# A change to a kernel

A Trainium2 kernel in raw Bass for eight cores. Each change is traced through the code before it is run; then its result is given, and at the end why.

## The inputs

From the reference program:

~~~python
kernel_name = 'mk_seq_postln_d1_jaxref_2048_572356'
def setup_inputs(seed: int = 0):
    np.random.seed(seed)
    _w = jnp.asarray
    def _L0_attn_setup():
        import jax, jax.numpy as jnp
        import numpy as np
        D_MODEL = 2048
        NHEAD = 16
        LN_EPS = 1e-05
        key = jax.random.key(seed)
        ks = jax.random.split(key, 6)
        scale = 1.0 / np.sqrt(D_MODEL)
        return {'x': jax.random.normal(ks[0], (4, 4096, D_MODEL), dtype=jnp.float32), 'Wq': jax.random.normal(ks[1], (D_MODEL, D_MODEL), dtype=jnp.float32) * scale, 'Wv': jax.random.normal(ks[2], (D_MODEL, D_MODEL), dtype=jnp.float32) * scale, 'Wg': jax.random.normal(ks[3], (D_MODEL, D_MODEL), dtype=jnp.float32) * scale, 'Wo': jax.random.normal(ks[4], (D_MODEL, D_MODEL), dtype=jnp.float32) * scale, 'beta': jnp.full((NHEAD,), -0.2, dtype=jnp.float32), 'ln_g': jnp.ones((D_MODEL,), dtype=jnp.float32), 'ln_b': jnp.zeros((D_MODEL,), dtype=jnp.float32)}
    _L0_attn_in = _L0_attn_setup()
    def _L0_ffn_setup():
        import jax, jax.numpy as jnp
        import numpy as np
        HIDDEN = 2048
        INTER = 8192
        BATCH, LOCAL_SEQ = (2, 4096)
        key = jax.random.key(seed)
        k1, k2, k3 = jax.random.split(key, 3)
        h_shard = jax.random.normal(k1, (BATCH, LOCAL_SEQ, HIDDEN), dtype=jnp.float32)
        w_gate_up = jax.random.normal(k2, (2 * INTER, HIDDEN), dtype=jnp.float32) * 0.02
        w_down = jax.random.normal(k3, (HIDDEN, INTER), dtype=jnp.float32) * 0.02
        return {'h_shard': h_shard, 'w_gate_up': w_gate_up, 'w_down': w_down}
    _L0_ffn_in = _L0_ffn_setup()
    _d = {
        "L0_attn_x": _L0_attn_in["x"],
        "L0_attn_Wq": _L0_attn_in["Wq"],
        "L0_attn_Wv": _L0_attn_in["Wv"],
        "L0_attn_Wg": _L0_attn_in["Wg"],
        "L0_attn_Wo": _L0_attn_in["Wo"],
        "L0_attn_beta": _L0_attn_in["beta"],
        "L0_attn_ln_g": _L0_attn_in["ln_g"],
        "L0_attn_ln_b": _L0_attn_in["ln_b"],
        "L0_ffn_w_gate_up": _L0_ffn_in["w_gate_up"],
        "L0_ffn_w_down": _L0_ffn_in["w_down"],
    }
    _x0 = _d["L0_attn_x"]
    _d["L0_attn_x"] = jax.random.normal(jax.random.fold_in(jax.random.key(seed), 1), (4, 2048, 2048), dtype=_x0.dtype)
    del _x0
    return _d
~~~

## The kernel

This version passes the check below. Parts that the changes do not touch are left out, as marked.

~~~python
import contextlib
import numpy as np
import concourse.bass as bass
import concourse.mybir as mybir
from concourse.bass_utils import run_bass_kernel_spmd
F32 = mybir.dt.float32
BF16 = mybir.dt.bfloat16
AF = mybir.ActivationFunctionType
ALU = mybir.AluOpType
AX = mybir.AxisListType
AP = bass.AP
D = 2048
TOK = 1024
INTER = 8192
H = 16
KT = D // 128
NCH = TOK // 128
NT = 512
NPAIR = INTER // 128
WP = 8
NW = NPAIR // WP
EPS = 1e-5
NWARM = 14
NPAN = 3 * KT - 12
RING = 8
GURING = 4
KB = 1024
BLOCKS = [(0, 2), (2, 7), (7, 16)]
SIDE0 = [[], [(2, 3), (3, 5), (5, 7)], [(7, 9), (9, 11), (11, 13), (13, 15), (15, 16)]]
PANELS = [4, 2, 1]
def sum_count(b, side, g):
    return g // 2 + 1 + 4 * side if b == 0 else 12 + 24 * (b - 1) + 8 * side + g + 1
def bank_of(g):
    return g % 6
def panel_slot(i):
    return i % RING
def panel_count(i):
    return i // RING + 1
def unit_of(u):
    return (u % 4, u // 4) if u < 8 else (u // 2, u % 2)
def pair_done(j):
    return 4 + j + 1 if j < 4 else 2 * j + 2
def last_pieces(ci):
    whole = [(n * 512, 512, n) for n in range(4)]
    return whole if ci < NCH - 1 else whole[:3] + [(1536, 256, 3), (1792, 256, 3)]
ROW_CUTS = (0, 640, 1216, D)
def build_program():
    nc = bass.Bass("TRN2", target_bir_lowering=False)
    dram = lambda n, sh: nc.dram_tensor(n, sh, F32, kind="ExternalInput").ap()
    x_t = dram("x_t", [128, KT * TOK])
    x_loc = dram("x_loc", [TOK, D])
    x_car = dram("x_car", [TOK, D])
    cflag = dram("cflag", [1, 1])
    wq0 = dram("wq0", [128, KT * 512])
    wq12 = dram("wq12", [128, 2 * KT * 512])
    wpan = dram("wpan", [NPAN * 128, KT * 128])
    wo = dram("wo", [128, KT * D])
    wgu = dram("wgu", [NPAIR * 128, 2 * KT * 128])
    wd = dram("wd", [NW * 4 * 128, WP * 512])
    beta16 = dram("beta16", [1, H])
    lng_col = dram("lng_col", [128, KT])
    lnb_col = dram("lnb_col", [128, KT])
    out_loc = nc.dram_tensor("out_loc", [TOK, D], F32, kind="ExternalOutput").ap()
    es = contextlib.ExitStack()
    sem = lambda n: es.enter_context(nc.semaphore(n))
    small = lambda n, sh, dt: es.enter_context(nc.sbuf_tensor(n, sh, dt))
    arena = small("arena", [128, 192 * KB // 4], F32)
    base = nc.sbuf_base - 192 * KB
    RA, RB, RC, RD = base, base + 32 * KB, base + 64 * KB, base + 128 * KB
    at = lambda n, sh, dt, off: nc.alloc_sbuf_tensor_at(n, sh, dt, offset=off)
    act = at("act", [128, NCH * D], BF16, RA)
    x_f = at("x_f", [128, 2 * TOK], F32, RA)
    w_f = at("w_f", [128, 2 * 512], F32, RA + 8 * KB)
    xT = at("xT", [128, KT * TOK], BF16, RB)
    gu = at("gu", [128, GURING * 2 * D], BF16, RB)
    wo_s = at("wo_s", [128, KT * D], BF16, RC)
    xcar = at("xcar", [128, NCH * D], BF16, RC + 32 * KB)
    hbuf = at("hbuf", [128, 2 * WP * TOK], BF16, RC)
    wd_s = at("wd_s", [128, 4 * WP * 512], BF16, RC + 32 * KB)
    ring = at("ring", [128, RING * KT * 128], BF16, RD)
    part = [at("part01", [128, 16 * NT], F32, RD + 32 * KB), at("part2", [128, 8 * NT], F32, RC)]
    ring2 = at("ring2", [128, KT * 512], BF16, RC + 16 * KB)
    gate = at("gate", [128, 8 * TOK], BF16, RD + 32 * KB)
    st = at("st", [128, TOK], F32, RD + 48 * KB)
    sq = at("sq", [128, TOK], F32, RD + 52 * KB)
    s1 = at("s1", [128, TOK], F32, RD + 56 * KB)
    s2 = at("s2", [128, TOK], F32, RD + 60 * KB)
    acc = at("acc", [128, NCH * D], F32, RD)
    atmp = small("atmp", [128, 2 * TOK], F32)
    abase = nc.sbuf_base - 8 * KB
    xb = at("xb", [128, 2 * D], BF16, abase)
    xsq = at("xsq", [128, 256], F32, abase)
    sil = small("sil", [128, 2 * NT], F32)
    warm = at("warm", [128, NT], BF16, nc.sbuf_base - 4 * KB)
    wr = at("wr", [128, 128], F32, nc.sbuf_base - 4 * KB)
    junk = at("junk", [128, 2 * NT], F32, nc.sbuf_base - 4 * KB)
    ones = small("ones", [128, 128], F32)
    lng = small("lng", [128, KT], F32)
    lnb = small("lnb", [128, KT], F32)
    lam = small("lam", [128, H], F32)
    ll = small("ll", [128, H], F32)
    cfl = small("cfl", [128, 1], F32)
    rcol = small("rcol", [128, NCH], F32)
    wred = small("wred", [128, NCH * H], BF16)
    x0s = small("x0s", [128, KT], BF16)
    ecol = small("ecol", [128, H * KT], BF16)
    epsc = small("epsc", [128, 1], F32)
    bns = small("bns", [128, 2 * 24], F32)
    mv = small("mv", [128, 2 * 2], F32)
    rn = small("rn", [128, 2 * 2], F32)
    fs = small("fs", [128, 2 * 16], F32)
    fm = small("fm", [128, 2 * 2], F32)
    fv = small("fv", [128, 2], F32)
    fe = small("fe", [128, 2], F32)
    fr = small("fr", [128, 2 * 2], F32)
    P = [es.enter_context(nc.psum_tensor(f"p{i}", [128, 512], F32)) for i in range(8)]
    def act_k(k, n2=None):
        if n2 is None:
            return AP(act, k * 128, [[NCH * D, 128], [D, NCH], [1, 128]])
        return AP(act, n2 * 4 * D + k * 128, [[NCH * D, 128], [D, 4], [1, 128]])
    def as_chunks(t, width, off, n):
        return AP(t, off, [[width, 128], [128, n], [1, 128]])
    d_small = sem("d_small")
    d_h = [sem(f"d_h{k}") for k in range(2)]
    d_st = [[sem(f"d_st{b}_{i}") for i in range(len(p))] for b, p in enumerate(SIDE0)]
    d_ws = [[[sem(f"d_w{b}_{e}_{i}") for i in range(4 // PANELS[b])] for e in (1, 2)] for b in range(3)]
    d_ring = [sem(f"d_ring{i}") for i in range(RING)]
    d_car, d_wo = sem("d_car"), sem("d_wo")
    d_xr = [sem(f"d_xr{i}") for i in range(NCH)]
    d_tr = [sem(f"d_tr{i}") for i in range(NCH)]
    d_gu = [sem(f"d_gu{i}") for i in range(GURING)]
    d_wd = [sem(f"d_wd{i}") for i in range(5)]
    d_out = sem("d_out")
    s_st, s_grp, s_z, s_lst, s_wo = sem("s_st"), sem("s_grp"), sem("s_z"), sem("s_lst"), sem("s_wo")
    s_gate, s_up, s_dn = sem("s_gate"), sem("s_up"), sem("s_dn")
    s_iota, s_fsc = sem("s_iota"), sem("s_fsc")
    s_castw, s_pact, s_table = sem("s_castw"), sem("s_pact"), sem("s_table")
    s_lam, s_ll, s_wexp, s_qev, s_col = sem("s_lam"), sem("s_ll"), sem("s_wexp"), sem("s_qev"), sem("s_col")
    s_sq, s_mu, s_std, s_aff, s_gsil = sem("s_sq"), sem("s_mu"), sem("s_std"), sem("s_aff"), sem("s_gsil")
    s_std2, s_xb, s_fsil = sem("s_std2"), sem("s_xb"), sem("s_fsil")
    s_fsq, s_fstd, s_on2 = sem("s_fsq"), sem("s_fstd"), sem("s_on2")
    s_warm, s_castx, s_pdve = sem("s_warm"), sem("s_cast"), sem("s_pdve")
    s_x0, s_wmul, s_wred, s_e, s_scan = sem("s_x0"), sem("s_wmul"), sem("s_wred"), sem("s_e"), sem("s_scan")
    s_y, s_s1, s_s2, s_msq, s_var = sem("s_y"), sem("s_s1"), sem("s_s2"), sem("s_msq"), sem("s_var")
    s_rstd, s_ln1, s_ar, s_a, s_y2 = sem("s_rstd"), sem("s_ln1"), sem("s_ar"), sem("s_a"), sem("s_y2")
    s_wev, s_bn, s_mv, s_rs2, s_nm2 = sem("s_wev"), sem("s_bn"), sem("s_mv"), sem("s_rs2"), sem("s_nm2")
    s_accn, s_fh, s_dacc = sem("s_accn"), sem("s_fh"), sem("s_dacc")
    s_fsum, s_fmean, s_fvar, s_fsq5 = sem("s_fsum"), sem("s_fmean"), sem("s_fvar"), sem("s_fsq5")
    s_frs, s_fnm, s_on1 = sem("s_frs"), sem("s_fnm"), sem("s_on1")
    def part_of(side, g):
        t = part[side // 2]
        return t, (8 if side == 2 else 16) * NT, (8 * (side % 2) + g) * NT
    blk = es.enter_context(nc.Block())
    @blk.sync
    def _(sy):
        for k in range(2):
            sy.dma_start(x_f[:, k * TOK:(k + 1) * TOK], x_t[:, k * TOK:(k + 1) * TOK]).then_inc(d_h[k], 16)
        sy.wait_ge(s_st, 64)
        sy.dma_start(lam[:, :], AP(beta16.tensor, 0, [[0, 128], [1, H]])).then_inc(d_small, 16)
        sy.dma_start(cfl[:, :], AP(cflag.tensor, 0, [[0, 128], [1, 1]])).then_inc(d_small, 16)
        sy.dma_start(lng[:, :], lng_col).then_inc(d_small, 16)
        sy.dma_start(lnb[:, :], lnb_col).then_inc(d_small, 16)
        for ci in (2, 3, 0, 1, 4, 5, 6, 7):
            if ci < 4:
                sy.wait_ge(s_grp, {2: 60, 3: 64, 0: 68, 1: 72}[ci])
            elif ci == 4:
                sy.wait_ge(s_y2, 12)
            elif ci == 5:
                sy.wait_ge(s_y2, 16)
            sy.dma_start(acc[:, ci * D:(ci + 1) * D],
                         x_loc[ci * 128:(ci + 1) * 128, :]).then_inc(d_xr[ci], 16)
        for c in range(NCH):
            sy.wait_ge(s_wo, 4 * (c + 1))
            sy.wait_ge(s_xb, c + 1)
            sy.dma_start_transpose(AP(act, c * D, [[NCH * D, 128], [128, KT], [1, 128]]),
                                   xb[:, (c % 2) * D:(c % 2 + 1) * D]).then_inc(d_tr[c], 16)
        for ci in range(NCH):
            for e in range(2):
                sy.wait_ge(s_on1, 2 * ci + e + 1)
                sy.dma_start(out_loc[ci * 128:(ci + 1) * 128, ROW_CUTS[e]:ROW_CUTS[e + 1]],
                             acc[:, ci * D + ROW_CUTS[e]:ci * D + ROW_CUTS[e + 1]]).then_inc(d_out, 16)
        sy.wait_ge(d_out, 16 * 3 * NCH)
    @blk.gpsimd
    def _(g):
        def startup(b, i):
            k0, k1 = SIDE0[b][i]
            g.dma_start(xT[:, k0 * TOK:k1 * TOK], x_t[:, k0 * TOK:k1 * TOK]).then_inc(d_st[b][i], 16)
            g.dma_start(ring[:, k0 * 512:k1 * 512], wq0[:, k0 * 512:k1 * 512]).then_inc(d_st[b][i], 16)
        def other_side(b, side, i):
            k0, k1 = BLOCKS[b]
            n = PANELS[b] * (k1 - k0) * 128
            o = k0 * 512 + i * n
            dst = ring[:, KT * 512 + o:KT * 512 + o + n] if side == 1 else ring2[:, o:o + n]
            src = wq12[:, (side - 1) * KT * 512 + o:(side - 1) * KT * 512 + o + n]
            g.dma_start(dst, src).then_inc(d_ws[b][side - 1][i], 16)
        def panel(i):
            s = panel_slot(i)
            if i >= 8:
                g.wait_ge(s_grp, 2 * (i - 8) + 2)
            else:
                g.wait_ge(s_st, 56 if i < 4 else 64)
            g.dma_start(ring[:, s * D:(s + 1) * D],
                        wpan[i * 128:(i + 1) * 128, :]).then_inc(d_ring[s], 16)
        def carry(c):
            g.dma_start(xcar[:, c * D:(c + 1) * D],
                        x_car[c * 128:(c + 1) * 128, :]).then_inc(d_car, 16)
        for b in range(3):
            for i in range(len(SIDE0[b])):
                startup(b, i)
            for side in (1, 2):
                for i in range(4 // PANELS[b]):
                    other_side(b, side, i)
            if b == 0:
                g.iota(rcol[:, :], [[-128, NCH]], base=TOK - 1, channel_multiplier=-1,
                       allow_small_or_imprecise_dtypes=True)
                g.memset(epsc[:, :], EPS).then_inc(s_iota, 1)
        g.memset(fs[:, :], 0.0).then_inc(s_fsc, 1)
        g.wait_ge(s_fsc, 1)
        for m in range(2):
            g.memset(fs[:, m * 16 + 15:m * 16 + 16], EPS * D * D).then_inc(s_fsc, 1)
        g.memset(ones[:, :], 1.0).then_inc(s_iota, 1)
        for i in range(4):
            panel(i)
        for c in range(4):
            carry(c)
        panel(4)
        for c in range(4, NCH):
            carry(c)
        for i in range(5, NPAN):
            panel(i)
            if i % 2 == 1:
                k = (i - 5) // 2
                if k == 0:
                    g.wait_ge(s_pdve, sum_count(2, 2, 7))
                if k == 8:
                    g.wait_ge(s_z, 2)
                g.dma_start(wo_s[:, k * D:(k + 1) * D], wo[:, k * D:(k + 1) * D]).then_inc(d_wo, 16)
        g.wait_ge(s_grp, 72)
        for j in range(NPAIR):
            if j >= GURING:
# ... lines 241 to 243 left out
            if j >= WP and j % 2 == 0:
                si = (j - WP) // 2
                if si == 0:
                    g.wait_ge(s_wo, 32)
                if si >= 4:
                    g.wait_ge(s_dn, 8 * (si - 4) + 8)
                g.dma_start(wd_s[:, (si % 4) * WP * 512:(si % 4 + 1) * WP * 512],
                            wd[si * 128:(si + 1) * 128, :]).then_inc(d_wd[si % 4], 16)
        for n in (0, 1, 3, 2):
# ... lines 253 to 257 left out
            else:
                g.wait_ge(s_up, pair_done(60))
                g.dma_start(gu[:, 0:WP * 512],
                            wd[si * 128:(si + 1) * 128, :]).then_inc(d_wd[4], 16)
    @blk.tensor
    def _(t):
        t.wait_ge(s_warm, 1)
        for _ in range(NWARM):
            t.matmul(P[7][:, :], warm[:, 0:128], warm[:, :], start=True, stop=True)
        def startup_mm(b, side, g, k):
            p, n2 = g // 2, g % 2
            k0, k1 = BLOCKS[b]
            if side == 0:
                w = ring[:, k * 512 + p * 128:k * 512 + (p + 1) * 128]
            else:
                o = k0 * 512 + (p * (k1 - k0) + k - k0) * 128
                w = ring[:, KT * 512 + o:KT * 512 + o + 128] if side == 1 else ring2[:, o:o + 128]
            return t.matmul(P[g][:, :], w, xT[:, k * TOK + n2 * NT:k * TOK + (n2 + 1) * NT],
                            start=(k == k0), stop=(k == k1 - 1))
        def startup_bank(b, side, g):
            if side == 0 and b == 0:
                return
            b0, side0 = (b, side - 1) if side else (b - 1, 2)
            if b0 == 0 and g % 2:
                t.wait_ge(s_pact, g // 2 + 1 + 4 * side0)
            else:
                t.wait_ge(s_pdve, sum_count(b0, side0, g))
        for b in range(3):
            for k in range(*BLOCKS[b]):
# ... lines 287 to 292 left out
                for g in ([0, 2, 4, 6, 1, 3, 5, 7] if k == 0 else range(8)):
# ... lines 294 to 298 left out
                    if k == BLOCKS[b][1] - 1:
                        mm.then_inc(s_st, 1)
            for side in (1, 2):
                for g in range(8):
# ... lines 303 to 305 left out
                    for k in range(*BLOCKS[b]):
                        mm = startup_mm(b, side, g, k)
                    mm.then_inc(s_st, 1)
        def panel_mm(i, g, n2, k):
            s = panel_slot(i)
            return t.matmul(P[bank_of(g)][:, :],
                            ring[:, s * D + k * 128:s * D + (k + 1) * 128],
                            xT[:, k * TOK + n2 * NT:k * TOK + (n2 + 1) * NT],
                            start=(k == 0), stop=(k == KT - 1))
        def panel_group(i, g, n2):
            for k in range(KT):
                mm = panel_mm(i, g, n2, k)
            mm.then_inc(s_grp, 1)
        def bank_free(g):
            old = g - 6
            if old < 0:
                t.wait_ge(s_pdve, sum_count(2, 2, g))
            elif old < 8:
                t.wait_ge(s_qev, old + 1)
            elif old < 40:
                t.wait_ge(s_scan, 2 * ((old - 8) // 2) + (2 if old % 2 == 0 else 1))
            else:
                t.wait_ge(s_gsil, old - 40 + 1)
        for i in range(4):
            t.wait_ge(d_ring[panel_slot(i)], 16 * panel_count(i))
            for n2 in range(2):
# ... lines 332 to 337 left out
                t.wait_ge(s_wred, 1)
                t.wait_ge(s_pdve, sum_count(2, 2, 6))
                for k in range(KT):
                    mm = panel_mm(i, g, n2, k)
                    dt = 8 * n2 + k // 2
                    if k == KT - 1:
                        mm.then_inc(s_grp, 1)
                    for c in range(4 * (k % 2), 4 * (k % 2) + 4):
                        z = t.matmul(P[6][:, dt * H:(dt + 1) * H],
                                     xcar[:, c * D + dt * 128:c * D + (dt + 1) * 128],
                                     wred[:, c * H:(c + 1) * H],
                                     start=(c == 0), stop=(c == NCH - 1))
                z.then_inc(s_z, 1)
        for h in range(H):
            i = 4 + h
            t.wait_ge(d_ring[panel_slot(i)], 16 * panel_count(i))
            for e in range(2):
                g = 8 + 2 * h + e
                bank_free(g)
                if e == 1:
                    t.wait_ge(s_col, h + 1)
                panel_group(i, g, 1 - e)
        for dt in range(KT):
            i = 20 + dt
            t.wait_ge(d_ring[panel_slot(i)], 16 * panel_count(i))
            for e in range(2):
                g = 40 + 2 * dt + e
                bank_free(g)
                if dt == 0 and e == 1:
                    t.wait_ge(s_col, H + 1)
                panel_group(i, g, 1 - e)
            if dt in (1, 2):
                f = dt - 1
                if f == 0:
                    t.wait_ge(s_iota, 2)
                    t.wait_ge(s_pdve, sum_count(2, 2, 7))
                    t.wait_ge(s_e, H)
                    t.wait_ge(s_s1, H)
                    t.wait_ge(s_s2, H - 1)
                else:
                    t.wait_ge(s_mu, 1)
                    t.wait_ge(s_var, 1)
                t.matmul(P[6][:, :], ones[:, :], s1[:, f * NT:(f + 1) * NT], start=True, stop=True)
                t.matmul(P[7][:, :], ones[:, :], s2[:, f * NT:(f + 1) * NT],
                         start=True, stop=True).then_inc(s_lst, 1)
        def wo_mm(ci, n, k):
            return t.matmul(P[(4 * ci + n) % 8][:, :],
                            act[:, ci * D + k * 128:ci * D + (k + 1) * 128],
                            wo_s[:, k * D + n * 512:k * D + (n + 1) * 512],
                            start=(k == 0), stop=(k == KT - 1))
        t.wait_ge(d_wo, 16 * KT)
        for n in range(4):
            t.wait_ge(s_gsil, [27, 28, 29, 30][n])
            for k in range(KT - 1):
                t.wait_ge(s_y2, k + 1)
                wo_mm(0, n, k)
        t.wait_ge(s_y2, KT)
        for n in range(4):
            wo_mm(0, n, KT - 1).then_inc(s_wo, 1)
        for ci in range(1, NCH):
            for n in range(4):
                idx = 4 * ci + n
                if idx >= 8:
                    t.wait_ge(s_wev, idx - 7)
                elif idx == 6:
                    t.wait_ge(s_mu, 2)
                    t.wait_ge(s_var, 2)
                for k in range(KT):
                    mm = wo_mm(ci, n, k)
                mm.then_inc(s_wo, 1)
        def unit(u):
            j, n2 = unit_of(u)
            off = (j % GURING) * 2 * D
            gb, ub = P[u % 2], P[2 + u % 2]
            t.wait_ge(d_gu[j % GURING], 16 * (j // GURING + 1))
            if u == 0 or u == 4:
                for c in range(u, u + 4):
                    t.wait_ge(d_tr[c], 16)
            if u < 2:
                t.wait_ge(s_wev, 25 + u)
            else:
                t.wait_ge(s_fsil, u - 1)
            for k in range(KT):
                mm = t.matmul(gb[:, :], gu[:, off + k * 128:off + (k + 1) * 128],
                              AP(act, n2 * 4 * D + k * 128, [[NCH * D, 128], [D, 4], [1, 128]]),
                              start=(k == 0), stop=(k == KT - 1))
            mm.then_inc(s_gate, 1)
# ... lines 425 to 428 left out
            for k in range(KT):
                mm = t.matmul(ub[:, :], gu[:, off + D + k * 128:off + D + (k + 1) * 128],
                              AP(act, n2 * 4 * D + k * 128, [[NCH * D, 128], [D, 4], [1, 128]]),
                              start=(k == 0), stop=(k == KT - 1))
            mm.then_inc(s_up, 1)
        def down_mm(w, q, ci, kk, rhs):
            hoff = (w % 2) * WP * TOK + kk * TOK + ci * 128
            return t.matmul(P[4 + q % 4][:, :], hbuf[:, hoff:hoff + 128], rhs,
                            start=(kk == 0), stop=(kk == WP - 1))
# ... lines 438 to 461 left out
        def last_rhs(n, kk, c0, cw):
            if n == 3:
                return gu[:, kk * 512 + c0 % 512:kk * 512 + c0 % 512 + cw]
            return wd_s[:, n * WP * 512 + kk * 512:n * WP * 512 + (kk + 1) * 512]
# ... lines 466 to 479 left out
    def _(sc):
        for k in range(2):
            sc.dma_start(w_f[:, k * 512:(k + 1) * 512], wq0[:, k * 512:(k + 1) * 512]).then_inc(d_h[k], 16)
        sc.wait_ge(s_warm, 1)
        sc.activation(junk[:, 512:513], warm[:, 0:1], AF.Copy).then_inc(s_table, 1)
        for k in range(2):
            sc.wait_ge(d_h[k], 32)
            sc.activation(ring[:, k * 512:(k + 1) * 512], w_f[:, k * 512:(k + 1) * 512],
                          AF.Copy).then_inc(s_castw, 1)
        for side in range(3):
            for g in range(1, 8, 2):
                sc.wait_ge(s_st, 8 * side + g + 1)
                pt, _, off = part_of(side, g)
                sc.activation(pt[:, off:off + NT], P[g][:, :], AF.Copy).then_inc(s_pact, 1)
        sc.wait_ge(d_small, 64)
        sc.activation(lam[:, :], lam[:, :], AF.Sigmoid).then_inc(s_lam, 1)
        sc.wait_ge(s_lam, 1)
        sc.activation(ll[:, :], lam[:, :], AF.Ln).then_inc(s_ll, 1)
        for g in range(8):
            if g == 2:
                sc.wait_ge(s_wmul, 1)
                sc.activation(wr[:, :], wr[:, :], AF.Exp).then_inc(s_wexp, 1)
            dt, n2 = 12 + g // 2, g % 2
            sc.wait_ge(s_grp, g + 1)
            sc.activation(act_k(dt, n2), as_chunks(P[bank_of(g)], 512, 0, 4), AF.Copy).then_inc(s_qev, 1)
        def column(h):
            if h == 0:
                sc.wait_ge(s_grp, 7)
            else:
                sc.wait_ge(s_grp, 8 + 2 * h)
            if h < H:
                sc.wait_ge(s_e, h + 1)
            col = AP(xT, 0, [[KT * TOK, 128], [TOK, KT]])
            src = ecol[:, h * KT:(h + 1) * KT] if h < H else x0s[:, :]
            sc.activation(col, src, AF.Copy).then_inc(s_col, 1)
        def square(h):
            sc.wait_ge(s_y, h + 1)
            if h >= 2:
                sc.wait_ge(s_s2, h - 1)
            dst = s2 if h == 0 else sq
            sc.activation(as_chunks(dst, TOK, 0, NCH), act_k(h), AF.Square).then_inc(s_sq, 1)
        for h in range(H):
            column(h)
            if h >= 2:
                square(h - 2)
        square(H - 2)
        column(H)
        square(H - 1)
        def silu(dt):
            for e in range(2):
                gi, n2 = 2 * dt + e, 1 - e
                if dt >= 8:
                    sc.wait_ge(s_y2, dt - 7)
                sc.wait_ge(s_grp, 40 + gi + 1)
                off = (dt % 8) * TOK + n2 * NT
                sc.activation(gate[:, off:off + NT], P[bank_of(40 + gi)][:, :],
                              AF.Silu).then_inc(s_gsil, 1)
        def mean_and_std(f):
            sl = slice(f * NT, (f + 1) * NT)
            sc.wait_ge(s_lst, f + 1)
            sc.activation(s1[:, sl], P[6][:, :], AF.Copy, scale=1.0 / D).then_inc(s_mu, 1)
            sc.wait_ge(s_var, f + 1)
            sc.activation(s2[:, sl], s2[:, sl], AF.Sqrt, bias=epsc[:, 0:1]).then_inc(s_std, 1)
        def affine(k):
            sc.wait_ge(s_a, k + 1)
            if k >= 2:
                sc.wait_ge(s_y2, k - 1)
            dst = st if k % 2 == 0 else sq
            sc.activation(dst[:, :], atmp[:, (k % 2) * TOK:(k % 2 + 1) * TOK], AF.Identity,
                          scale=lng[:, k:k + 1], bias=lnb[:, k:k + 1]).then_inc(s_aff, 1)
        sc.wait_ge(s_iota, 1)
        silu(0)
        silu(1)
        mean_and_std(0)
        silu(2)
        mean_and_std(1)
        silu(3)
        for dt in range(4, KT):
            for k in ([2 * dt - 8, 2 * dt - 7] if dt < 8 else [dt]):
                affine(k)
            silu(dt)
        def ln2(c):
            m = (c % 2) * 2
            sc.wait_ge(s_mv, c + 1)
            sc.activation(rn[:, m:m + 1], mv[:, m + 1:m + 2], AF.Sqrt,
                          bias=epsc[:, 0:1]).then_inc(s_std2, 1)
            sc.wait_ge(s_nm2, c + 1)
            if c >= 2:
                sc.wait_ge(d_tr[c - 2], 16)
            sc.activation(xb[:, (c % 2) * D:(c % 2 + 1) * D], acc[:, c * D:(c + 1) * D], AF.Identity,
                          scale=rn[:, m:m + 1], bias=rn[:, m + 1:m + 2]).then_inc(s_xb, 1)
        def ffn_silu(u):
            sc.wait_ge(s_gate, u + 1)
            if u >= 2:
                sc.wait_ge(s_fh, u - 1)
            sc.activation(sil[:, (u % 2) * NT:(u % 2 + 1) * NT], P[u % 2][:, :],
                          AF.Silu).then_inc(s_fsil, 1)
        for c in range(NCH):
# ... lines 578 to 581 left out
        for ci in range(NCH):
            m = ci % 2
            for n, (c0, cw, _) in enumerate(last_pieces(ci)[:4]):
# ... lines 585 to 588 left out
                if 4 * ci + n >= 2:
                    sc.wait_ge(s_fsq, 4 * ci + n - 1)
                sc.activation(junk[:, (n % 2) * NT:(n % 2) * NT + cw],
                              acc[:, ci * D + c0:ci * D + c0 + cw], AF.Square, scale=float(D) ** 0.5,
                              accum_out=fs[:, m * 16 + 8 + n:m * 16 + 9 + n]).then_inc(s_fsq, 1)
            sc.wait_ge(s_fvar, ci + 1)
            sc.activation(fr[:, 2 * m:2 * m + 1], fv[:, m:m + 1], AF.Sqrt,
                          scale=-1.0 / (D * D)).then_inc(s_fstd, 1)
            sc.wait_ge(s_fnm, ci + 1)
            sl = slice(ci * D + ROW_CUTS[2], (ci + 1) * D)
            sc.activation(acc[:, sl], acc[:, sl], AF.Identity, scale=fr[:, 2 * m:2 * m + 1],
                          bias=fr[:, 2 * m + 1:2 * m + 2]).then_inc(s_on2, 1)
            sc.wait_ge(s_on2, ci + 1)
            sc.dma_start(out_loc[ci * 128:(ci + 1) * 128, ROW_CUTS[2]:D], acc[:, sl]).then_inc(d_out, 16)
    @blk.vector
    def _(v):
        v.memset(warm[:, :], 0.0).then_inc(s_warm, 1)
        for k in range(2):
            v.wait_ge(d_h[k], 32)
            for n2 in range(2):
                o = k * TOK + n2 * NT
                v.tensor_copy(xT[:, o:o + NT], x_f[:, o:o + NT]).then_inc(s_castx, 1)
        for side in range(3):
            for g in range(0, 8, 2):
                v.wait_ge(s_st, 8 * side + g + 1)
                pt, _, off = part_of(side, g)
                v.tensor_copy(pt[:, off:off + NT], P[g][:, :]).then_inc(s_pdve, 1)
        for b in range(1, 3):
            for side in range(3):
                for g in range(8):
                    pt, width, off = part_of(side, g)
                    v.wait_ge(s_st, 24 * b + 8 * side + g + 1)
                    if b == 1:
                        if g % 2:
                            v.wait_ge(s_pact, 4 * side + g // 2 + 1)
                        else:
                            v.wait_ge(s_pdve, sum_count(0, side, g))
                        v.tensor_add(pt[:, off:off + NT], P[g][:, :],
                                     pt[:, off:off + NT]).then_inc(s_pdve, 1)
                    else:
                        v.wait_ge(s_pdve, sum_count(1, side, g))
                        v.tensor_add(act_k(4 * side + g // 2, g % 2), as_chunks(P[g], NT, 0, 4),
                                     as_chunks(pt, width, off, 4)).then_inc(s_pdve, 1)
        v.wait_ge(s_ll, 1)
        v.wait_ge(s_iota, 1)
        for c in range(NCH):
            op = v.tensor_scalar_mul(wr[:, c * H:(c + 1) * H], ll[:, :], rcol[:, c:c + 1])
# ... lines 636 to 641 left out
        v.wait_ge(s_castx, 4)
        v.tensor_copy(x0s[:, :], AP(xT, 0, [[KT * TOK, 128], [TOK, KT]])).then_inc(s_x0, 1)
        v.wait_ge(s_x0, 1)
        v.wait_ge(s_z, 2)
        for h in range(H):
            v.scalar_tensor_tensor(ecol[:, h * KT:(h + 1) * KT],
                                   AP(P[6], h, [[512, 128], [H, KT]]), lam[:, h:h + 1],
                                   x0s[:, :], ALU.mult, ALU.add).then_inc(s_e, 1)
        v.wait_ge(s_qev, 8)
        v.wait_ge(s_pdve, sum_count(2, 2, 7))
        for h in range(H):
            decay = AP(lam, h, [[H, 128], [0, NT]])
            v.wait_ge(s_grp, 8 + 2 * h + 2)
            if h:
                v.wait_ge(s_y, h)
            v.tensor_tensor_scan(st[:, 0:NT], decay, P[bank_of(8 + 2 * h + 1)][:, :], 0.0,
                                 ALU.mult, ALU.add).then_inc(s_scan, 1)
            v.wait_ge(s_scan, 2 * h + 1)
            v.tensor_tensor_scan(st[:, NT:TOK], decay, P[bank_of(8 + 2 * h)][:, :],
                                 st[:, NT - 1:NT], ALU.mult, ALU.add).then_inc(s_scan, 1)
            v.wait_ge(s_scan, 2 * h + 2)
            v.tensor_mul(act_k(h), act_k(h), as_chunks(st, TOK, 0, NCH)).then_inc(s_y, 1)
            v.wait_ge(s_y, h + 1)
            if h == 0:
                v.tensor_copy(as_chunks(s1, TOK, 0, NCH), act_k(h)).then_inc(s_s1, 1)
            else:
                v.wait_ge(s_s1, h)
                v.tensor_add(as_chunks(s1, TOK, 0, NCH), as_chunks(s1, TOK, 0, NCH),
                             act_k(h)).then_inc(s_s1, 1)
            if h >= 2:
                v.wait_ge(s_sq, h)
                if h >= 3:
                    v.wait_ge(s_s2, h - 2)
                v.tensor_add(s2[:, :], s2[:, :], sq[:, :]).then_inc(s_s2, 1)
        v.wait_ge(s_sq, H)
        v.wait_ge(s_s2, H - 2)
        v.tensor_add(s2[:, :], s2[:, :], sq[:, :]).then_inc(s_s2, 1)
        for f in range(2):
            sl = slice(f * NT, (f + 1) * NT)
            v.wait_ge(s_mu, f + 1)
            v.tensor_mul(st[:, sl], s1[:, sl], s1[:, sl]).then_inc(s_msq, 1)
            v.wait_ge(s_msq, f + 1)
            v.scalar_tensor_tensor(s2[:, sl], P[7][:, :], 1.0 / D, st[:, sl],
                                   ALU.mult, ALU.subtract).then_inc(s_var, 1)
            v.wait_ge(s_std, f + 1)
            v.reciprocal(s2[:, sl], s2[:, sl]).then_inc(s_rstd, 1)
            v.wait_ge(s_rstd, f + 1)
            v.scalar_tensor_tensor(s1[:, sl], s1[:, sl], -1.0, s2[:, sl],
                                   ALU.mult, ALU.mult).then_inc(s_ln1, 1)
        v.wait_ge(s_ln1, 2)
        def normalise(k):
            if k >= 2:
                v.wait_ge(s_aff, k - 1)
            a = as_chunks(atmp, 2 * TOK, (k % 2) * TOK, NCH)
            v.tensor_mul(a, act_k(k), as_chunks(s2, TOK, 0, NCH)).then_inc(s_ar, 1)
            v.wait_ge(s_ar, k + 1)
            v.tensor_add(a, a, as_chunks(s1, TOK, 0, NCH)).then_inc(s_a, 1)
        normalise(0)
        for k in range(KT):
            if k + 1 < KT:
                normalise(k + 1)
            v.wait_ge(s_aff, k + 1)
            v.wait_ge(s_gsil, 2 * k + 2)
            src = st if k % 2 == 0 else sq
            v.tensor_mul(act_k(k), as_chunks(src, TOK, 0, NCH),
                         as_chunks(gate, 8 * TOK, (k % 8) * TOK, NCH)).then_inc(s_y2, 1)
        for ci in range(NCH):
            m = ci % 2
            v.wait_ge(d_xr[ci], 16)
            for n in range(4):
                idx = 4 * ci + n
                sl = acc[:, ci * D + n * 512:ci * D + (n + 1) * 512]
                v.wait_ge(s_wo, idx + 1)
                v.tensor_add(sl, P[idx % 8][:, :], sl).then_inc(s_wev, 1)
                v.wait_ge(s_wev, idx + 1)
                v.bn_stats(bns[:, m * 24 + n * 6:m * 24 + n * 6 + 6], sl).then_inc(s_bn, 1)
            v.wait_ge(s_bn, 4 * ci + 4)
            if ci >= 2:
                v.wait_ge(s_std2, ci - 1)
            v.bn_aggr(mv[:, 2 * m:2 * m + 2], bns[:, m * 24:m * 24 + 24]).then_inc(s_mv, 1)
            v.wait_ge(s_std2, ci + 1)
            v.reciprocal(rn[:, 2 * m:2 * m + 1], rn[:, 2 * m:2 * m + 1]).then_inc(s_rs2, 1)
            v.wait_ge(s_rs2, ci + 1)
            v.scalar_tensor_tensor(rn[:, 2 * m + 1:2 * m + 2], mv[:, 2 * m:2 * m + 1], -1.0,
                                   rn[:, 2 * m:2 * m + 1], ALU.mult, ALU.mult).then_inc(s_nm2, 1)
            v.wait_ge(s_xb, ci + 1)
            v.wait_ge(s_nm2, ci + 1)
            v.tensor_scalar(acc[:, ci * D:(ci + 1) * D], acc[:, ci * D:(ci + 1) * D],
                            rn[:, 2 * m:2 * m + 1], rn[:, 2 * m + 1:2 * m + 2],
                            ALU.mult, ALU.add).then_inc(s_accn, 1)
        def down_sum(q, old, ci, n):
            sl = acc[:, ci * D + n * 512:ci * D + (n + 1) * 512]
            v.wait_ge(s_dn, q + 1)
            if q < 32:
                v.wait_ge(s_accn, NCH)
            else:
                v.wait_ge(s_dacc, old + 1)
            v.tensor_add(sl, sl, P[4 + q % 4][:, :]).then_inc(s_dacc, 1)
        for w in range(NW):
            for jj in range(WP):
                for e in range(2):
# ... lines 743 to 746 left out
                    if u == 0:
                        v.wait_ge(s_wo, 32)
                    v.wait_ge(s_up, u + 1)
                    v.wait_ge(s_fsil, u + 1)
# ... lines 751 to 759 left out
        for ci in range(NCH):
# ... lines 761 to 777 left out
            v.tensor_reduce(fm[:, 2 * m:2 * m + 2], AP(fs, m * 16, [[32, 128], [8, 2], [1, 8]]),
                            AX.X, ALU.add).then_inc(s_fsum, 1)
            v.wait_ge(s_fsum, ci + 1)
            v.scalar_tensor_tensor(fv[:, m:m + 1], fm[:, 2 * m:2 * m + 1], fm[:, 2 * m:2 * m + 1],
                                   fm[:, 2 * m + 1:2 * m + 2], ALU.mult, ALU.subtract).then_inc(s_fvar, 1)
            v.tensor_scalar_mul(fe[:, m:m + 1], fm[:, 2 * m:2 * m + 1], 1.0 / D).then_inc(s_fmean, 1)
            v.wait_ge(s_fstd, ci + 1)
            v.reciprocal(fr[:, 2 * m:2 * m + 1], fr[:, 2 * m:2 * m + 1]).then_inc(s_frs, 1)
            v.wait_ge(s_frs, ci + 1)
            v.wait_ge(s_fmean, ci + 1)
            v.scalar_tensor_tensor(fr[:, 2 * m + 1:2 * m + 2], fe[:, m:m + 1], -1.0,
                                   fr[:, 2 * m:2 * m + 1], ALU.mult, ALU.mult).then_inc(s_fnm, 1)
            for e in range(2):
                sl = acc[:, ci * D + ROW_CUTS[e]:ci * D + ROW_CUTS[e + 1]]
                v.tensor_scalar(sl, sl, fe[:, m:m + 1], fr[:, 2 * m:2 * m + 1],
                                ALU.subtract, ALU.mult).then_inc(s_on1, 1)
    es.close()
    return nc
_NC_CACHE = {}
def _get_nc():
    if "nc" not in _NC_CACHE:
        _NC_CACHE["nc"] = build_program()
    return _NC_CACHE["nc"]
def _panels(w, width):
    K, N = w.shape
    return w.reshape(K // 128, 128, N // width, width).transpose(2, 1, 0, 3).reshape(
        (N // width) * 128, (K // 128) * width)
# ... lines 805 to 833 left out
def kernel(L0_attn_x, L0_attn_Wq, L0_attn_Wv, L0_attn_Wg, L0_attn_Wo,
           L0_attn_beta, L0_attn_ln_g, L0_attn_ln_b,
           L0_ffn_w_gate_up, L0_ffn_w_down):
    B, S, _ = L0_attn_x.shape
# ... lines 838 to 851 left out
~~~

## The check

Each version is built for the chip and then run in the instruction-level simulator with its race detector on. The run must end, and the outputs must be finite and agree with the reference within bounds. A version can fail by a data race, a semaphore race, a deadlock, NaN or inf, wrong values, a read of memory that it has not written, or a refusal by the build. The simulator fills memory that was never written with NaN and refuses most reads of bytes that still belong to an earlier tile.

## Change 1, to the kernel above

~~~diff
--- before.py
+++ after.py
@@ -60,6 +60,7 @@
     beta16 = dram("beta16", [1, H])
     lng_col = dram("lng_col", [128, KT])
     lnb_col = dram("lnb_col", [128, KT])
+    ln1_row = nc.dram_tensor("ln1_row", [2, TOK], F32).ap()
     out_loc = nc.dram_tensor("out_loc", [TOK, D], F32, kind="ExternalOutput").ap()
     es = contextlib.ExitStack()
     sem = lambda n: es.enter_context(nc.semaphore(n))
@@ -94,7 +95,13 @@
     warm = at("warm", [128, NT], BF16, nc.sbuf_base - 4 * KB)
     wr = at("wr", [128, 128], F32, nc.sbuf_base - 4 * KB)
     junk = at("junk", [128, 2 * NT], F32, nc.sbuf_base - 4 * KB)
-    ones = small("ones", [128, 128], F32)
+    red = small("red", [128, 64], F32)
+    gat = small("gat", [32, 4 * 64], F32)
+    tot = small("tot", [32, 64], F32)
+    lnm = small("lnm", [32, 64], F32)
+    lnv = small("lnv", [32, 2 * 32], F32)
+    lns = small("lns", [32, 64], F32)
+    lnt = small("lnt", [32, 64], F32)
     lng = small("lng", [128, KT], F32)
     lnb = small("lnb", [128, KT], F32)
     lam = small("lam", [128, H], F32)
@@ -126,23 +133,26 @@
     d_ws = [[[sem(f"d_w{b}_{e}_{i}") for i in range(4 // PANELS[b])] for e in (1, 2)] for b in range(3)]
     d_ring = [sem(f"d_ring{i}") for i in range(RING)]
     d_car, d_wo = sem("d_car"), sem("d_wo")
+    d_gat, d_lnw, d_lnb = sem("d_gat"), sem("d_lnw"), sem("d_lnb")
     d_xr = [sem(f"d_xr{i}") for i in range(NCH)]
     d_tr = [sem(f"d_tr{i}") for i in range(NCH)]
     d_gu = [sem(f"d_gu{i}") for i in range(GURING)]
     d_wd = [sem(f"d_wd{i}") for i in range(5)]
     d_out = sem("d_out")
-    s_st, s_grp, s_z, s_lst, s_wo = sem("s_st"), sem("s_grp"), sem("s_z"), sem("s_lst"), sem("s_wo")
+    s_st, s_grp, s_z, s_wo = sem("s_st"), sem("s_grp"), sem("s_z"), sem("s_wo")
     s_gate, s_up, s_dn = sem("s_gate"), sem("s_up"), sem("s_dn")
     s_iota, s_fsc = sem("s_iota"), sem("s_fsc")
     s_castw, s_pact, s_table = sem("s_castw"), sem("s_pact"), sem("s_table")
     s_lam, s_ll, s_wexp, s_qev, s_col = sem("s_lam"), sem("s_ll"), sem("s_wexp"), sem("s_qev"), sem("s_col")
-    s_sq, s_mu, s_std, s_aff, s_gsil = sem("s_sq"), sem("s_mu"), sem("s_std"), sem("s_aff"), sem("s_gsil")
+    s_sq, s_std, s_aff, s_gsil = sem("s_sq"), sem("s_std"), sem("s_aff"), sem("s_gsil")
     s_std2, s_xb, s_fsil = sem("s_std2"), sem("s_xb"), sem("s_fsil")
     s_fsq, s_fstd, s_on2 = sem("s_fsq"), sem("s_fstd"), sem("s_on2")
     s_warm, s_castx, s_pdve = sem("s_warm"), sem("s_cast"), sem("s_pdve")
     s_x0, s_wmul, s_wred, s_e, s_scan = sem("s_x0"), sem("s_wmul"), sem("s_wred"), sem("s_e"), sem("s_scan")
     s_y, s_s1, s_s2, s_msq, s_var = sem("s_y"), sem("s_s1"), sem("s_s2"), sem("s_msq"), sem("s_var")
+    s_trn, s_red, s_tot, s_mean = sem("s_trn"), sem("s_red"), sem("s_tot"), sem("s_mean")
     s_rstd, s_ln1, s_ar, s_a, s_y2 = sem("s_rstd"), sem("s_ln1"), sem("s_ar"), sem("s_a"), sem("s_y2")
+    s_lnt = sem("s_lnt")
     s_wev, s_bn, s_mv, s_rs2, s_nm2 = sem("s_wev"), sem("s_bn"), sem("s_mv"), sem("s_rs2"), sem("s_nm2")
     s_accn, s_fh, s_dacc = sem("s_accn"), sem("s_fh"), sem("s_dacc")
     s_fsum, s_fmean, s_fvar, s_fsq5 = sem("s_fsum"), sem("s_fmean"), sem("s_fvar"), sem("s_fsq5")
@@ -160,6 +170,15 @@
         sy.dma_start(cfl[:, :], AP(cflag.tensor, 0, [[0, 128], [1, 1]])).then_inc(d_small, 16)
         sy.dma_start(lng[:, :], lng_col).then_inc(d_small, 16)
         sy.dma_start(lnb[:, :], lnb_col).then_inc(d_small, 16)
+        sy.wait_ge(s_red, 2)
+        for e in range(4):
+            sy.dma_start(gat[:, e * 64:(e + 1) * 64], red[32 * e:32 * e + 32, :]).then_inc(d_gat, 16)
+        sy.wait_ge(s_lnt, 1)
+        sy.dma_start(AP(ln1_row.tensor, 0, [[32, 32], [TOK, 2], [1, 32]]),
+                     AP(lnt, 0, [[64, 32], [32, 2], [1, 32]])).then_inc(d_lnw, 16)
+        sy.wait_ge(d_lnw, 16)
+        for t1, e in ((s2, 1), (s1, 0)):
+            sy.dma_start(t1[:, :], AP(ln1_row.tensor, e * TOK, [[0, 128], [1, TOK]])).then_inc(d_lnb, 16)
         for ci in (2, 3, 0, 1, 4, 5, 6, 7):
             if ci < 4:
                 sy.wait_ge(s_grp, {2: 60, 3: 64, 0: 68, 1: 72}[ci])
@@ -218,7 +237,6 @@
         g.wait_ge(s_fsc, 1)
         for m in range(2):
             g.memset(fs[:, m * 16 + 15:m * 16 + 16], EPS * D * D).then_inc(s_fsc, 1)
-        g.memset(ones[:, :], 1.0).then_inc(s_iota, 1)
         for i in range(4):
             panel(i)
         for c in range(4):
@@ -366,20 +384,6 @@
                 if dt == 0 and e == 1:
                     t.wait_ge(s_col, H + 1)
                 panel_group(i, g, 1 - e)
-            if dt in (1, 2):
-                f = dt - 1
-                if f == 0:
-                    t.wait_ge(s_iota, 2)
-                    t.wait_ge(s_pdve, sum_count(2, 2, 7))
-                    t.wait_ge(s_e, H)
-                    t.wait_ge(s_s1, H)
-                    t.wait_ge(s_s2, H - 1)
-                else:
-                    t.wait_ge(s_mu, 1)
-                    t.wait_ge(s_var, 1)
-                t.matmul(P[6][:, :], ones[:, :], s1[:, f * NT:(f + 1) * NT], start=True, stop=True)
-                t.matmul(P[7][:, :], ones[:, :], s2[:, f * NT:(f + 1) * NT],
-                         start=True, stop=True).then_inc(s_lst, 1)
         def wo_mm(ci, n, k):
             return t.matmul(P[(4 * ci + n) % 8][:, :],
                             act[:, ci * D + k * 128:ci * D + (k + 1) * 128],
@@ -400,8 +404,9 @@
                 if idx >= 8:
                     t.wait_ge(s_wev, idx - 7)
                 elif idx == 6:
-                    t.wait_ge(s_mu, 2)
-                    t.wait_ge(s_var, 2)
+                    t.wait_ge(s_e, H)
+                elif idx == 7:
+                    t.wait_ge(s_pdve, sum_count(2, 2, 7))
                 for k in range(KT):
                     mm = wo_mm(ci, n, k)
                 mm.then_inc(s_wo, 1)
@@ -534,12 +539,6 @@
                 off = (dt % 8) * TOK + n2 * NT
                 sc.activation(gate[:, off:off + NT], P[bank_of(40 + gi)][:, :],
                               AF.Silu).then_inc(s_gsil, 1)
-        def mean_and_std(f):
-            sl = slice(f * NT, (f + 1) * NT)
-            sc.wait_ge(s_lst, f + 1)
-            sc.activation(s1[:, sl], P[6][:, :], AF.Copy, scale=1.0 / D).then_inc(s_mu, 1)
-            sc.wait_ge(s_var, f + 1)
-            sc.activation(s2[:, sl], s2[:, sl], AF.Sqrt, bias=epsc[:, 0:1]).then_inc(s_std, 1)
         def affine(k):
             sc.wait_ge(s_a, k + 1)
             if k >= 2:
@@ -549,11 +548,10 @@
                           scale=lng[:, k:k + 1], bias=lnb[:, k:k + 1]).then_inc(s_aff, 1)
         sc.wait_ge(s_iota, 1)
         silu(0)
-        silu(1)
-        mean_and_std(0)
-        silu(2)
-        mean_and_std(1)
-        silu(3)
+        sc.wait_ge(s_var, 1)
+        sc.activation(lnv[:, 32:64], lnv[:, 0:32], AF.Sqrt, bias=epsc[0:32, 0:1]).then_inc(s_std, 1)
+        for dt in (1, 2, 3):
+            silu(dt)
         for dt in range(4, KT):
             for k in ([2 * dt - 8, 2 * dt - 7] if dt < 8 else [dt]):
                 affine(k)
@@ -676,19 +674,30 @@
         v.wait_ge(s_sq, H)
         v.wait_ge(s_s2, H - 2)
         v.tensor_add(s2[:, :], s2[:, :], sq[:, :]).then_inc(s_s2, 1)
-        for f in range(2):
-            sl = slice(f * NT, (f + 1) * NT)
-            v.wait_ge(s_mu, f + 1)
-            v.tensor_mul(st[:, sl], s1[:, sl], s1[:, sl]).then_inc(s_msq, 1)
-            v.wait_ge(s_msq, f + 1)
-            v.scalar_tensor_tensor(s2[:, sl], P[7][:, :], 1.0 / D, st[:, sl],
-                                   ALU.mult, ALU.subtract).then_inc(s_var, 1)
-            v.wait_ge(s_std, f + 1)
-            v.reciprocal(s2[:, sl], s2[:, sl]).then_inc(s_rstd, 1)
-            v.wait_ge(s_rstd, f + 1)
-            v.scalar_tensor_tensor(s1[:, sl], s1[:, sl], -1.0, s2[:, sl],
-                                   ALU.mult, ALU.mult).then_inc(s_ln1, 1)
-        v.wait_ge(s_ln1, 2)
+        v.wait_ge(s_s1, H)
+        v.transpose(atmp[:, 0:TOK], s1[:, :]).then_inc(s_trn, 1)
+        v.wait_ge(s_s2, H - 1)
+        v.transpose(atmp[:, TOK:2 * TOK], s2[:, :]).then_inc(s_trn, 1)
+        for e in range(2):
+            v.wait_ge(s_trn, e + 1)
+            v.tensor_reduce(red[:, e * 32:(e + 1) * 32], AP(atmp, e * TOK, [[2 * TOK, 128], [32, 32], [1, 32]]),
+                            AX.X, ALU.add).then_inc(s_red, 1)
+        v.wait_ge(d_gat, 64)
+        v.tensor_reduce(tot[:, :], AP(gat, 0, [[256, 32], [1, 64], [64, 4]]), AX.X, ALU.add).then_inc(s_tot, 1)
+        v.wait_ge(s_tot, 1)
+        v.tensor_scalar_mul(lnm[:, :], tot[:, :], 1.0 / D).then_inc(s_mean, 1)
+        v.wait_ge(s_mean, 1)
+        v.tensor_mul(tot[:, 0:32], lnm[:, 0:32], lnm[:, 0:32]).then_inc(s_msq, 1)
+        v.wait_ge(s_msq, 1)
+        v.tensor_sub(lnv[:, 0:32], lnm[:, 32:64], tot[:, 0:32]).then_inc(s_var, 1)
+        v.wait_ge(s_std, 1)
+        v.reciprocal(lns[:, 32:64], lnv[:, 32:64]).then_inc(s_rstd, 1)
+        v.wait_ge(s_rstd, 1)
+        v.scalar_tensor_tensor(lns[:, 0:32], lnm[:, 0:32], -1.0, lns[:, 32:64],
+                               ALU.mult, ALU.mult).then_inc(s_ln1, 1)
+        v.wait_ge(s_ln1, 1)
+        v.transpose(lnt[:, :], lns[:, :]).then_inc(s_lnt, 1)
+        v.wait_ge(d_lnb, 32)
         def normalise(k):
             if k >= 2:
                 v.wait_ge(s_aff, k - 1)
~~~

### Trace

1. Hunks in order.
 - DRAM `ln1_row` [2, 1024] F32 is added, with no `kind`.
 - SBUF `ones` goes; `red`, `gat`, `tot`, `lnm`, `lnv`, `lns`, `lnt` come.
 - Semaphores: `d_gat`, `d_lnw`, `d_lnb`, `s_trn`, `s_red`, `s_tot`, `s_mean`, `s_lnt` come; `s_lst`, `s_mu` go.
 - Sync queue: four gather DMAs, one write to DRAM, two broadcast loads into `s2` and `s1`, all before the `acc` loads.
 - GpSimd: the memset of `ones` and its `s_iota` increment go.
 - TensorE: the ones-matmuls on P[6] and P[7] go with their waits; idx 6 waits `s_e`, idx 7 waits `s_pdve`.
 - ScalarE: `mean_and_std` becomes one Sqrt on `lnv` after `silu(0)`.
 - VectorE: transposes, reductions, small statistics, a transpose back, and a wait on `d_lnb`.

2. Space, in bytes per partition. Arena 196608, `atmp` 8192, `sil` 4096: 208896. Remaining small tensors: `lng`, `lnb`, `lam`, `ll` 256; `cfl` 4; `rcol` 32; `wred` 256; `x0s` 32; `ecol` 512; `epsc` 4; `bns` 192; `mv` 16; `rn` 16; `fs` 128; `fm` 16; `fv` 8; `fe` 8; `fr` 16. Sum 1496. New: 256 + 1024 + 5 × 256 = 2560, since 32-partition tensors reserve their bytes everywhere. Total 212952. The Trainium skill's SBUF page gives 224 KiB less 16 KiB of descriptor scratch, about 208 KiB, or 212992. That leaves 40 bytes. If each allocation were rounded to 32 bytes, 168 more would give 213120, 128 above. No printed line shows such rounding in the raw allocator; this remains a live risk and is not settled.

3. Do the transposes produce sums for the right tokens? The VectorE transpose works on 32×32 blocks: `atmp[32q+i, 32b+j] = s1[32q+j, 32b+i]`. Reducing j gives `red[32q+i, 32e+b]`, quadrant q's sum for token 32b+i. For q=2, i=5, b=10, row 69 column 10 holds token 325. Last: row 127, b=31 is token 1023. The indexing agrees.

4. Gather: DMA e copies `red[32e:32e+32]` to `gat[:, 64e:64e+64]`; e=3 ends at column 256. `AP(gat, 0, [[256, 32], [1, 64], [64, 4]])` sums columns c, c+64, c+128, c+192. All 256 are written, and `d_gat` reaches 4 × 16 = 64. A full-count wait covers all four.

5. Statistics. `lnm` is mean in 0:32 and second moment in 32:64. `tot[:,0:32]` is overwritten only after `s_mean` 1, so its reader is done. `lnv[:,0:32]` is second moment minus mean squared; Sqrt adds `epsc[0:32]`, written before `s_iota` 1. `lns[:,32:64]` is rstd and `lns[:,0:32]` is -mean·rstd. Each same-engine dependency has its wait: `s_tot`, `s_mean`, `s_msq`, `s_rstd`, `s_ln1`. Every column of `lns` is written before the transpose back.

6. Return order. `lnt[b, 32e+i] = lns[i, 32e+b]`, token 32b+i. The DRAM address is 32b + 1024e + i: b=0 starts at 0; b=31, i=31, e=1 ends at 2047, the tensor's last element. Row 1 goes to `s2`, row 0 to `s1`, matching `normalise`, which multiplies by `s2` and adds `s1`. A swap is excluded.

7. Can the broadcast read old DRAM bytes? `sy.wait_ge(d_lnw, 16)` lies between write and loads; the skill's DMA page requires the completion semaphore rather than queue order. The source repeats through step 0, while the destination names each element once. `d_lnb` reaches 32 before the first normalise.

8. Can the loads overwrite `s1` or `s2` too early? Additions: `s_s1` reaches 16, `s_s2` reaches 14 in the loop plus 1 = 15. Both transposes wait for these. The reductions wait `s_trn` 1 and 2, Sync waits `s_red` 2 and later `s_lnt`. ScalarE's only write to `s2`, square 0, precedes `s_sq` 16. Thus all old accesses finish first.

9. `atmp`: its halves are free before `normalise`; the reductions read after `s_trn`, and `normalise(0)` overwrites after a chain through `s_red` 2, `d_gat` and `d_lnb`. `xb` and the alias `xsq` occupy it later in the printed uses. `st` is no longer touched by statistics; affine 0 writes it after `s_a`, behind the final scan reads.

10. Cycle check. ScalarE finishes square 15, then `silu(0)` needs `s_grp` 42. TensorE group 41 uses bank 5 after group 35, already scanned. Group 46 needs `s_gsil` 1, supplied before the `s_var` wait. VectorE gives `s_red`, Sync gathers without needing ScalarE, VectorE gives `s_var`, ScalarE gives `s_std`, VectorE gives `s_lnt`, Sync gives `d_lnb`. The later `acc` loads are behind this but nothing in it needs them. No circular edge appears.

11. Removed TensorE waits: `s_iota` 2, `s_pdve` for (2,2,7), `s_e` H, `s_s1`, `s_s2`, `s_mu`, `s_var`. P[6] is next written at idx 6, now after all 16 `ecol` reads. P[7] is next written at idx 7, after `sum_count(2,2,7)` = 12+24+16+8 = 60, its last evacuation. Idx 4 and 5 stay behind `s_y2` 16, which includes `s_gsil` 32. Remaining `s_iota` waits need only 1.

12. Overlay with `acc`: chunk 7 covers `s1` and `s2`, and its load follows `s_y2` 16, so all normalise reads are complete. Chunks 0 to 3 keep their `s_grp` waits.

13. Legality: the VectorE transposes run SBUF to SBUF with dims divisible by 32. The skill gives no fp32 restriction for that path; the 2-byte rule is for DMA transpose. New DMA patterns step partitions in dim 0 only. An unspecified DRAM kind is left to the builder. About 134 semaphores are named, below the 256 on the core, of which some are reserved.

14. Weighing: no ordering, index or value fault was found. The riskiest new access is the DMA into live `s1`/`s2`, closed by `sy.wait_ge(s_lnt, 1)` with `v.wait_ge(d_lnb, 32)`. The main doubt is the 40-byte margin of step 2, which would surface as a build refusal. The forecast is a pass.

Verdict before the run: it passes the check (chance of passing: 73 in 100).

### Result

The version was refused by the build.

~~~text
AssertionError: ran out of SBUF while allocating tensor rn (dt.float32[128, 4]); need 16B, have 16B (base=229328, top=229344)
  line 854, in kernel: res = run_bass_kernel_spmd(_get_nc(), in_maps, core_ids=list(range(8)))
  line 808, in _get_nc: _NC_CACHE["nc"] = build_program()
  line 117, in build_program: rn = small("rn", [128, 2 * 2], F32)
  line 67, in <lambda>: small = lambda n, sh, dt: es.enter_context(nc.sbuf_tensor(n, sh, dt))
~~~

## Trying a fix

Step 2 named this risk. `mv` ends at base=229328; a 32-byte-aligned start puts `rn` at 229344, the top. `rn` through `fr` need 272 bytes more. Bytes 1024 to 2047 of `sil` lie idle until the FFN, so the 1024-byte `gat` placed there supplies the space.

~~~diff
--- before.py
+++ after.py
@@ -96,6 +96,6 @@
     wr = at("wr", [128, 128], F32, nc.sbuf_base - 4 * KB)
     junk = at("junk", [128, 2 * NT], F32, nc.sbuf_base - 4 * KB)
+    gat = at("gat", [32, 4 * 64], F32, nc.sbuf_base - 3 * KB)
     red = small("red", [128, 64], F32)
-    gat = small("gat", [32, 4 * 64], F32)
     tot = small("tot", [32, 64], F32)
     lnm = small("lnm", [32, 64], F32)
~~~

The last tensor should end at 228592, 752 bytes below the top. `warm`, `wr` and the early `junk` element miss the bytes of `gat`. The first `sil` write follows `s_gate`, behind `s_y2` and `s_tot`, so the reduction has read `gat`. Remaining risks are the fp32 VectorE transposes, the DRAM tensor without a `kind`, and a 32-partition tensor placed by offset. None shows a fault in the printed code, so a pass is likely. Chance of passing: 80 in 100.

The patched version passed the check.

The run confirms the placement: the build accepts the program and the check passes, though the patched version was not run on a chip. The patch cures the fault for the check and keeps the whole change, with no wait added. It gives up no overlap that the printed lines show. Lines left out also use `sil` and `wr`, so "lie idle until the FFN" rests on printed uses and the passing run.

## Why change 1 failed

The deciding rule is that every SBUF tensor must fit below the allocator's top with its start rounded up to 32 bytes. The top comes from the message, and the rounding is inferred from it; the skill's SBUF page gives only about 208 KiB.

Counted back from the message, the tensors start at 16512 and the usable span is 212832. Before the change the list ended 1776 bytes inside it. The change adds 2048.

On a chip. The build refuses this version, so no program exists and nothing reaches a chip.

The trace in hindsight. Step 2 went wrong. Its raw sum, 212952, is correct, but it compared that with exactly 212992, "That leaves 40 bytes", although the page says "about 208 KiB". The message implies a span of 212832, so even the raw sum is 120 over.

The step also computed 213120 for sizes rounded to 32 bytes, 128 over its own limit, and then set it aside because "No printed line shows such rounding". The printed code has 4-byte `cfl` and `epsc`, 8-byte `fv` and `fe` and 16-byte `mv`, `rn` and `fm` among its tensors, so starts rounded to 32 bytes add 152 bytes of padding, more than the 40; starts rounded to 16 would add exactly 40, and to 8 only 8. A 40-byte margin against an approximate limit should have led the forecast. Step 14 named this doubt but still chose a pass.

Step 13's "About 134 semaphores" is off: the declarations give 129, still below the 256 on the core, of which some are reserved. The pass of the patched version, in which only the place of `gat` and the addresses of the `small` tensors after it differ, agrees with the ordering and index steps 3 to 12.

To carry over. When a change adds `small` SBUF tensors to a nearly full raw allocation, sum them with every start rounded to 32 bytes and treat the roughly 208 KiB limit as approximate. A margin of tens of bytes against an approximate limit does not support a forecast that the build accepts the kernel.
